# A change to a kernel

A Trainium2 kernel in raw Bass. Each change is traced through the code before it is run; then its result is given, and at the end why.

## The inputs

From the reference program:

~~~python
kernel_name = 'mk_lm_tower_d1_tok_ids1024_r4_7cb979'
~~~

The reference program's inputs, by name, type and shape:

~~~text
x: int32 [32, 128]
L0_tok_level_emb: float32 [32, 256]
L0_attn_w_in: float32 [512, 256]
L0_attn_b_in: float32 [512]
L0_attn_w_dt: float32 [256, 256]
L0_attn_b_dt: float32 [256]
L0_attn_A_log: float32 [256, 16]
L0_attn_w_B: float32 [16, 256]
L0_attn_b_B: float32 [16]
L0_attn_w_C: float32 [16, 256]
L0_attn_b_C: float32 [16]
L0_attn_D: float32 [256]
L0_attn_w_out: float32 [256, 256]
L0_attn_b_out: float32 [256]
L0_attn_gamma: float32 [256]
L0_attn_beta: float32 [256]
L0_ffn_router_w: float32 [8, 256]
L0_ffn_w1: float32 [8, 256, 1024]
L0_ffn_w2: float32 [8, 1024, 256]
~~~

## The kernel

This version passes the check below. Parts that the changes do not touch are left out, as marked.

~~~python
import concourse.bass as bass
from concourse import mybir
from contextlib import ExitStack
BATCH, SEQ = 32, 128
NTOK = BATCH * SEQ
LEVELS = 32
HID = 256
STATE = 16
FFN = 1024
EXPERTS = 8
TOPK = 2
CAP = max(1, int(1.25 * NTOK / EXPERTS * TOPK))
TOK_SCALE = 0.15
EPS = 1e-5
P = 128
GCH = P // STATE
GROUPS = HID // GCH
CHUNK = 512
NCHUNK = NTOK // CHUNK
TILES = CHUNK // P
COPIES = 4 * LEVELS
COMBOS = 3 * LEVELS
PAIRS = CHUNK // 2
PG = GROUPS // 2
NPAIR = NTOK // 2
TAB_UP = 8.0
ARG_UP = 256.0
ARG_MAX = 240.0
TT = 256
REGION = TOPK * CAP
DUMMY_ROW = EXPERTS * REGION
FR = 3
FTILES = (TOPK * NTOK + EXPERTS * (TT - 1)) // TT
NROWS = DUMMY_ROW + TT
XW = HID + EXPERTS + 1
INIT_PARTS = 9
DROP = 1.0e6
X_UP = 16.0
W_UP = 64.0
H_UP = 16.0
def channel_order():
    order = []
    for half in range(2):
        for row in range(P):
            strip, block, e = row // 32, (row % 32) // GCH, row % GCH
            order.append(half * P + (4 * block + strip) * GCH + e)
    return order
def program(nc, x_tok, level_emb, w_inT, b_in, w_dtT, b_dt, a_log, w_BT, b_B, w_CT, b_C, d_skip,
            w_outT, b_out, gamma, beta, router_wT, w1, w2, out):
    f32, bf16, f16, i32 = mybir.dt.float32, mybir.dt.bfloat16, mybir.dt.float16, mybir.dt.int32
    ALU, ACT, AX = mybir.AluOpType, mybir.ActivationFunctionType, mybir.AxisListType
    ctx = ExitStack()
    with ctx:
        def sb(name, shape, dt=f32):
            return ctx.enter_context(nc.sbuf_tensor(name, shape, dt))
        def ps(name, shape, dt=f32):
            return ctx.enter_context(nc.psum_tensor(name, shape, dt))
        def sem(name):
            return ctx.enter_context(nc.semaphore(name))
        level_dram = nc.dram_tensor("level_scratch", [2, BATCH, SEQ // 2], f16, kind="Internal").ap()
        code_dram = nc.dram_tensor("code_scratch", [BATCH, SEQ // 2], f16, kind="Internal").ap()
        rows_dram = nc.dram_tensor("dispatch_rows", [NROWS, XW], f32, kind="Internal").ap()
        WSEC = 2 * FFN
        weights = sb("weights", [P, EXPERTS * 4 * WSEC], f16)
        W1H, W1L, W2H, W2L = range(4)
        def wsec(e, which, at, n):
            return weights[:, bass.ds((e * 4 + which) * WSEC + at, n)]
        scratch = weights[:, 4 * 4 * WSEC:].bitcast(f32)
        T_N = HID * STATE
# ... lines 70 to 72 left out
        QUARTERS = 4
        QN, QG = T_N // QUARTERS, PG // QUARTERS
# ... lines 75 to 87 left out
        def part(phase, n, dt=f32):
            words = n if dt in (f32, i32) else n // 2
            at = used[phase]
            used[phase] += words
            assert used[phase] <= arena_n
            a = arena[:, at:at + words]
            return a if dt == f32 else a.bitcast(dt)
        SC, SDX, SCB, SZ, SRB, SHB = [0] + [P + k * HID for k in range(5)]
        NSMALL = P + 5 * HID
        SMALL_AT = (0, SDX, SZ, NSMALL)
# ... lines 98 to 107 left out
        ARING, CRING = 4, 4
# ... lines 109 to 116 left out
        PIECE = FFN // 2
        PIECES = 8
# ... lines 119 to 126 left out
        SEGS = 2 * CHUNK // SEQ
        def segs(t):
            return t.rearrange("p (s k) -> p s k", s=SEGS)
        def slot_of(n, at_first, later):
            return n % at_first if n < PG else n % later
        def last_user(n, at_first, later):
            mine = slot_of(n, at_first, later)
            return next((m for m in range(n - 1, -1, -1) if slot_of(m, at_first, later) == mine), None)
        def ring_slot(n):
            return ring[slot_of(n, RING0, RING)]
        def even_part(n):
            return ring_slot(n)[:, 0:CHUNK]
        def odd_part(n):
            return ring_slot(n)[:, CHUNK:]
        def both_parts(n, j):
            return ring_slot(n).rearrange("p (two q k) -> p two q k", two=2, q=2)[:, :, j, :]
        def aslot(n):
            return a_slots[slot_of(n, ARING0, ARING)]
        def caslot(n):
            return ca_slots[slot_of(n, CRING0, CRING)]
        rows4 = sb("rows4", [P, TILES, HID])
        x2T = [x.rearrange("p (j c t) -> p j c t", j=2, c=2) for x in (spare[:, 1536:2048], spare[:, 2048:2560])]
        payload = [sb("payload", [P, TILES, XW]), spare[:, 0:TILES * XW].rearrange("p (j w) -> p j w", j=TILES)]
        x_hi = [pay[:, :, 0:HID].bitcast(f16)[:, :, 0:HID] for pay in payload]
# ... lines 151 to 161 left out
        wo = sb("wo", [P, 2, HID])
        rw = sb("rw", [P, 2, EXPERTS])
        segmask = sb("segmask", [P, TILES * EXPERTS])
        row_base = sb("row_base", [P, EXPERTS])
# ... lines 166 to 171 left out
        def tmp(parts, *dims):
            n = 1
            for d in dims:
                n *= d
            at = pro_at[0]
            pro_at[0] += n
            assert pro_at[0] <= 2 * WSEC
            return pro[0:parts, at:at + n]
# ... lines 180 to 188 left out
        NP = HID + 2 * STATE
# ... lines 190 to 209 left out
        NE = EXPERTS
# ... lines 211 to 228 left out
        REGION_TILES = REGION // TT
        FIRST_LATE = 3
        LATE_PER_STEP = 4
        STARTS = [0] * FIRST_LATE + [PIECES // LATE_PER_STEP * k + 6 for k in range(EXPERTS - FIRST_LATE)]
        PEELED = 5
        LEAST_TILES = FR * PEELED + 3
        MAX_TILES = FTILES + STARTS[-1]
        FT = -(-MAX_TILES // FR) * FR + FR
# ... lines 237 to 241 left out
        def row(n):
            at = row_at[0]
            row_at[0] += n
            assert row_at[0] <= 2 * CHUNK
            return v_sb[0:1, at:at + n]
# ... lines 247 to 249 left out
        cnt, n8, nt, ntc, begin, steps_ = row(2 * NE), row(NE), row(NE), row(NE), row(NE), row(NE)
        ex, bel, rw1, rw2 = row(FT), row(FT), row(FT), row(FT)
        real, ex2 = row(FT), row(FT)
        tile_expert = sb("tile_expert", [1, FT], i32)
        tile_row = sb("tile_row", [1, FT], i32)
        tile_count = sb("tile_count", [1, 1], i32)
        tgate = [part(1, 2) for k in range(FR)]
        gate = [part(1, 2) for k in range(FR)]
        tok_i = [part(1, 2, i32) for k in range(FR)]
        bank = [ps(f"bank{k}", [P, CHUNK]) for k in range(4)]
        zbank = bank[0]
        misc = ps("misc", [P, CHUNK])
        abank, cbank, bbank = bank[0], bank[1:3], [bank[3], misc]
        ybank = ps("ybank", [P, CHUNK])
        pre = ps("pre", [P, TILES * HID])
        xTp16 = misc[:, :].bitcast(f16).rearrange("p (l c t) -> p l c t", l=2, c=2)
        def item_bank(kind, n, k):
            return bbank[b_at[kind, n, k] % 2]
        def logit_bank(cp):
            return item_bank("L", cp, 0)[:, 0:TILES * NE].rearrange("p (j e) -> p j e", e=NE)
        def count_bank(cp):
            return item_bank("N", cp, 0)[:, 0:2 * P].rearrange("p (k f) -> p k f", k=2)[:, :, 0:TILES * 2 * NE]
        yb = [ybank, pre[:, 0:CHUNK], pre[:, CHUNK:2 * CHUNK]]
        ld_tok, ld_emb, ld_w, ld_p, ld_a, ld_d, ld_g = [sem(f"ld_{k}") for k in ("tok", "emb", "w", "p", "a", "d", "g")]
        consts = sem("consts")
        consts2 = sem("consts2")
        rows_init = sem("rows_init")
        vstep = sem("vstep")
        lev_out, lev_back = sem("lev_out"), sem("lev_back")
        p_var, p_std, p_x0, p_x0T, p_x0Ts, p_xs, p_x, p_z, p_xsT, p_xsTs, p_dbc, p_abs, p_exp = [
            sem(f"p_{k}") for k in ("var", "std", "x0", "x0T", "x0Ts", "xs", "x", "z", "xsT", "xsTs", "dbc", "abs", "exp")]
        p_zc, p_ez, p_eA, p_dtx, p_shift, p_before, p_hot, onehot_ready = [
            sem(f"p_{k}") for k in ("zc", "ez", "eA", "dtx", "shift", "before", "hot", "onehot")]
        ident_ready = sem("ident_ready")
        q_arg, q_decay, q_val, q_hi, q_own, q_before, q_bval, q_bhi, s_val, s_hi = [
            sem(f"q_{k}") for k in ("arg", "decay", "val", "hi", "own", "before", "bval", "bhi", "sval", "shi")]
        slots_clear = sem("slots_clear")
        ac_ready, b_table_ready, s_ready, small_pool = sem("ac_ready"), sem("b_table"), sem("s_ready"), sem("small_pool")
        a_ready, a_copied, ca_ready, ca_copied = sem("a_ready"), sem("a_copied"), sem("ca_ready"), sem("ca_copied")
        b_ready, scan_done, sum_done, v_done = sem("b_ready"), sem("scan_done"), sem("sum_done"), sem("v_done")
        even_v, even_p, odd_p = sem("even_v"), sem("even_p"), sem("odd_p")
        pre_ready, hb_ready, var1, std1, t1_ready, h_ready = [
            sem(k) for k in ("pre_ready", "hb_ready", "var1", "std1", "t1_ready", "h_ready")]
        var2, std2, nrm2, x2_ready, hi_ready, logit_taken = [
            sem(k) for k in ("var2", "std2", "nrm2", "x2_ready", "hi_ready", "logit_taken")]
        hot_ready, cnt_taken, route_done, h_stored = [
            sem(k) for k in ("hot_ready", "cnt_taken", "route_done", "h_stored")]
        scattered = [sem(f"scattered{k}") for k in range(2)]
        w_loaded = [sem(f"w_loaded{k}") for k in range(4)]
        w_hi, w_lo = sem("w_hi"), sem("w_lo")
        tiles_ready, scan_phase_over = sem("tiles_ready"), sem("scan_phase_over")
        f_in = [sem(f"f_in{k}") for k in range(FR)]
        f_tp, f_xT, f_h, f_g, f_hi, f_lo, f_y, f_tg, f_gate, f_meta, f_ys, f_out = [
            sem(f"f_{k}") for k in ("tp", "xT", "h", "g", "hi", "lo", "y", "tg", "gate", "meta", "ys", "out")]
        STEPS = (NCHUNK + 3) * PG
        NG = NCHUNK * PG
        T_SUM = 4
        L_STEP, N_STEP = 41, 45
        AFTER_A = (("C", 0, 0), ("Z", 9, 0), ("Z", 15, 1), ("T", 39, 0), ("T", 40, 1))
        AFTER_B = (("L", L_STEP, 0), ("N", N_STEP, 0))
        def after_decay(n):
            return [(kind, (n - at) // PG, k) for kind, at, k in AFTER_A
                    if (n - at) % PG == 0 and 0 <= (n - at) // PG < NCHUNK]
        def after_input(n):
            return [(kind, (n - at) // PG, k) for kind, at, k in AFTER_B
                    if (n - at) % PG == 0 and 0 <= (n - at) // PG < NCHUNK]
        A_ORDER = [item for n in range(STEPS) for item in ([("A", n, 0)] if n < NG else []) + after_decay(n)]
        B_ORDER = [("B", 0, 0)] + [item for n in range(STEPS)
                                   for item in ([("B", n + 1, 0)] if n + 1 < NG else []) + after_input(n)]
        a_at = {item: k for k, item in enumerate(A_ORDER)}
        b_at = {item: k for k, item in enumerate(B_ORDER)}
        VEC_EVEN = [4, 9, 14]
        POOL_EVEN = [g for g in range(PG) if g not in VEC_EVEN]
        def evens(group_list, n):
            c, g = divmod(n, PG)
            return len(group_list) * c + sum(1 for k in group_list if k < g)
        S_GATE, S_STATS1, S_GAMMA, S_H = (23, 7), (12, 14, 16, 18), 19, 26
        S_STATS2, S_NORM2, S_LOW = 28, 35, 46
        S_CHOOSE, S_PLACE = 2 * (L_STEP - PG) + 3, 2 * (N_STEP - PG) + 3
        A_STD1, A_STD2, A_NORM2, A_HIGH = 23, 34, 39, 42
        T_PROJECT, T_BASE = (9, 11, 13, 15), 23
        EARLY_CHUNKS = 6
        PER_CHUNK = FIRST_LATE * PIECES // EARLY_CHUNKS
        def piece_slot(k):
            return 4 + 7 * k
        def early_pieces(c):
            return [PER_CHUNK * (c - 1) + k for k in range(PER_CHUNK)] if 1 <= c <= EARLY_CHUNKS else []
        def late_pieces(i):
            t = FIRST_LATE * PIECES + LATE_PER_STEP * i
            return list(range(t, min(t + LATE_PER_STEP, EXPERTS * PIECES)))
        def pieces_before(i):
            return PIECES * sum(1 for s_ in STARTS if s_ <= i)
        def piece_stage(t):
            if t < FIRST_LATE * PIECES:
                return stage[:, (t % 2) * PIECE:(t % 2 + 1) * PIECE]
            return late_stage[t % 4]
        def wait(eng, s, n):
            if not isinstance(n, int) or n > 0:
                eng.wait_ge(s, n)
        def chunks(body):
            for c in range(NCHUNK + 3):
                body(c, c < NCHUNK, 1 <= c <= NCHUNK, 2 <= c <= NCHUNK + 1)
        def tile_steps(eng, *parts):
            count = eng.value_load(tile_count[0:1, 0:1], min_val=LEAST_TILES, max_val=MAX_TILES)
            for i in range(FR * PEELED):
                for part_, _ in parts:
                    part_(i // FR, i % FR)
            with eng.Fori(PEELED, -(-MAX_TILES // FR)) as m:
                for u in range(FR):
                    for part_, tiles_ahead in parts:
                        with eng.If(count > FR * m + u + tiles_ahead):
                            part_(m, u)
                        eng.end_ifs()
        def ahead(m, u, k):
            return FR * (m + (u + k) // FR) + (u + k) % FR, (u + k) % FR, m + (u + k) // FR
        block = ctx.enter_context(nc.Block())
        @block.sync
        def _(sp_):
# ... lines 368 to 389 left out
            dma(wo[:, :, :], w_outT.rearrange("(c p) n -> p c n", p=P)).then_inc(ld_g, 16)
            dma(rw[:, :, :], router_wT.rearrange("(c p) n -> p c n", p=P)).then_inc(ld_g, 16)
            sp_.wait_ge(lev_out, 32)
            dma(lev_all.rearrange("p two k -> p (two k)"),
# ... lines 394 to 402 left out
            def load_piece(t):
                early = t < FIRST_LATE * PIECES
                wait(sp_, w_lo, t - 1 if early else t - 3)
                e, k = divmod(t, PIECES)
                dst = piece_stage(t)
                if k < 4:
                    src = w1[bass.ds(e, 1), (k // 2) * P:(k // 2 + 1) * P, (k % 2) * PIECE:(k % 2 + 1) * PIECE]
                    dma(dst, src.rearrange("e p n -> p (e n)")).then_inc(w_loaded[t % 4], 16)
                else:
                    src = w2[bass.ds(e, 1), (k - 4) * 2 * P:(k - 3) * 2 * P, :].rearrange("e (j p) n -> p (e j) n", p=P)
                    dma(dst.rearrange("p (j n) -> p j n", j=2), src).then_inc(w_loaded[t % 4], 16)
            def store_h(cp):
                sp_.wait_ge(h_ready, TILES * cp + TILES)
                rows = out[bass.ds(cp * CHUNK, CHUNK), :].rearrange("(j p) n -> p j n", p=P)
                dma(rows, rows4[:, :, :]).then_inc(h_stored, 16)
            def body(c, main, prev, prev2):
                for q in range(GROUPS):
                    if main:
                        for k, t in enumerate(early_pieces(c)):
                            if q == max(piece_slot(k - 1), 0):
                                load_piece(t)
                    if prev and q == S_H + 1:
                        store_h(c - 1)
            chunks(body)
            for k in range(2):
                sp_.wait_ge(scattered[k], 16 * TILES * NCHUNK)
            sp_.wait_ge(tiles_ready, 1)
            sp_.wait_ge(scan_phase_over, 3)
            def load_x(i, s, first):
                if not first:
                    sp_.wait_ge(f_tp, i - FR + 1)
                    sp_.wait_ge(f_meta, i - FR + 1)
                row = sp_.value_load(tile_row[0:1, bass.ds(i, 1)], min_val=0, max_val=DUMMY_ROW)
                dma(x_in[s], rows_dram[bass.ds(row, TT), :].rearrange("(s p) w -> p s w", p=P)).then_inc(f_in[s], 16)
# ... lines 437 to 440 left out
            def step(m, u):
                load_x(FR * (m + 1) + u, u, False)
                if isinstance(m, int):
                    for t in late_pieces(FR * m + u + 1):
                        load_piece(t)
            tile_steps(sp_, (step, 2))
        @block.gpsimd
        def _(pool):
            g = nc.gpsimd
            n = [0]
            def link(ins):
                ins.then_inc(consts, 1)
                n[0] += 1
                pool.wait_ge(consts, n[0])
            def diag(t, last=False):
                link(g.memset(t[:, :], 0.0))
                link(g.affine_select(out=t[:, :], in_=t[:, :], compare_op=ALU.not_equal, fill=1.0, base=0,
                                     pattern=[[-1, P]], channel_multiplier=1))
# ... lines 459 to 510 left out
            DQ = QN // STATE
            def input_own(k):
                pool.wait_ge(p_dtx, 1)
                wait(pool, q_bval, k)
                g.tensor_tensor(b_own.rearrange(grid, n=STATE),
                                tmps[3][0:COMBOS, k * DQ:(k + 1) * DQ].unsqueeze(2).to_broadcast([COMBOS, DQ, STATE]),
                                dbc[0:COMBOS, HID:HID + STATE].unsqueeze(1).to_broadcast([COMBOS, DQ, STATE]),
                                ALU.mult).then_inc(q_own, 1)
# ... lines 519 to 525 left out
            def mul_even(c, g_):
                n_ = PG * c + g_
                pool.wait_ge(scan_done, n_ + 1)
                pool.wait_ge(ca_copied, n_ + 1)
                g.tensor_tensor(segs(even_part(n_))[:, :, 1:], segs(odd_part(n_))[:, :, 0:SEQ // 2 - 1],
                                segs(caslot(n_))[:, :, 1:], ALU.mult).then_inc(even_p, 1)
            def clear_later_slots():
                pool.wait_ge(ac_ready, QUARTERS)
                pool.wait_ge(b_table_ready, QUARTERS)
                pool.wait_ge(onehot_ready, 8)
                for k in range(RING0, RING):
                    g.memset(segs(ring[k][:, 0:CHUNK])[:, :, 0:1], 0.0)
                for k in range(ARING0, ARING):
                    g.memset(segs(a_slots[k])[:, :, 0:1], 0.0)
                pool.drain().then_inc(slots_clear, 1)
            def mul_odd(c, g_):
                n_ = PG * c + g_
                pool.wait_ge(scan_done, n_ + 1)
                if g_ == 0:
                    pool.wait_ge(a_copied, a_at["C", c, 0] + 1)
                if g_ in VEC_EVEN:
                    pool.wait_ge(even_v, evens(VEC_EVEN, n_) + 1)
                else:
                    pool.wait_ge(even_p, evens(POOL_EVEN, n_) + 1)
                pair = odd_part(n_).rearrange("p (q k) -> p q k", q=2)
                g.tensor_tensor(pair, pair, c_sb[c % 2].unsqueeze(1).to_broadcast([P, 2, PAIRS]), ALU.mult).then_inc(odd_p, 1)
            def send(cp, j, k):
                if j == 0 and k == 0:
                    pool.wait_ge(route_done, cp + 1)
                    pool.wait_ge(rows_init, 16 * (2 * INIT_PARTS + 1))
                g.indirect_dma_start(
                    out=rows_dram, out_offset=bass.IndirectOffsetOnAxis(slot_i[cp % 2][:, j, k:k + 1], 0),
                    in_=payload[cp % 2][:, j, :], in_offset=None, bounds_check=last_row,
                    oob_is_err=False).then_inc(scattered[cp % 2], 16)
            def body(c, main, prev, prev2):
                pairs = [(j, k) for j in range(TILES) for k in range(TOPK)]
                for g_ in range(PG):
                    if main:
                        if c == 0 and g_ == PG - 1:
                            clear_later_slots()
                        if g_ in POOL_EVEN:
                            mul_even(c, g_)
                        mul_odd(c, g_)
                        if c == 0 and g_ in (3, 7):
                            input_own(g_ // QG + 2)
                    if c >= 3 and g_ % 2 == 1:
                        send(c - 3, *pairs.pop(0))
            chunks(body)
            def step(m, u):
# ... lines 575 to 579 left out
                pool.reg_add(sums_sent, sums_sent, 32)
                pool.wait_ge(h_stored, 16 * NCHUNK)
                for k in range(2):
                    g.indirect_dma_start(
# ... lines 584 to 588 left out
            for k in range(2):
                pool.wait_ge(scattered[k], 16 * TILES * NCHUNK)
            pool.wait_ge(f_out, sums_sent)
        @block.scalar
        def _(act):
            A = nc.scalar.activation
# ... lines 595 to 602 left out
            LOW = slice(2 * LEVELS, COPIES)
            def decay_quarter(k):
                act.wait_ge(q_arg, k + 1)
                wait(act, q_val, k - 1)
                wait(act, q_bval, k - 1)
                A(decay[k % 2], ac_val[k % 2], ACT.Exp, scale=-1.0 / ARG_UP).then_inc(q_decay, 1)
            def high_quarter(k):
                act.wait_ge(q_val, k + 1)
                wait(act, ac_ready, k)
                A(ac_hi, ac_val[k % 2], ACT.Copy).then_inc(q_hi, 1)
            def high_input(k):
                act.wait_ge(q_bval, k + 1)
                A(bh_table[:, k * QN:(k + 1) * QN], b_val[k % 2], ACT.Copy).then_inc(q_bhi, 1)
            def high_small(k):
                act.wait_ge(s_val, k + 1)
                if k:
                    act.wait_ge(small_pool, 4)
                cols = slice(SMALL_AT[k], SMALL_AT[k + 1])
                A(small_h[LOW, cols], small[LOW, cols], ACT.Copy).then_inc(s_hi, 1)
# ... lines 622 to 638 left out
            def decay_a(c, g):
                n_ = PG * c + g
                act.wait_ge(a_ready, a_at["A", n_, 0] + 1)
                if n_ == PG:
                    act.wait_ge(slots_clear, 1)
                before = last_user(n_, ARING0, ARING)
                if before is not None:
                    act.wait_ge(scan_done, before + 1)
                A(segs(aslot(n_))[:, :, 1:], segs(abank[:, :])[:, :, 1:], ACT.Exp, scale=-1.0 / ARG_UP).then_inc(a_copied, 1)
            def copy_ca(c, g):
                n_ = PG * c + g
                act.wait_ge(ca_ready, n_ + 1)
                before = last_user(n_, CRING0, CRING)
                if before is not None:
                    if before % PG in VEC_EVEN:
                        act.wait_ge(even_v, evens(VEC_EVEN, before) + 1)
                    else:
                        act.wait_ge(even_p, evens(POOL_EVEN, before) + 1)
                A(caslot(n_), cbank[n_ % 2][:, :], ACT.Copy).then_inc(ca_copied, 1)
            def copy_c(c):
                wait(act, odd_p, PG * (c - 1))
                act.wait_ge(a_ready, a_at["C", c, 0] + 1)
                A(c_sb[c % 2], abank[:, 0:PAIRS], ACT.Copy).then_inc(a_copied, 1)
            def copy_z(c, half):
                act.wait_ge(a_ready, a_at["Z", c, half] + 1)
                wait(act, v_done, 2 * c + half)
                A(z_sb, abank[:, :], ACT.Copy, scale=1.0 / (TAB_UP * TAB_UP)).then_inc(a_copied, 1)
            def copy_turned(cp, k):
                act.wait_ge(a_ready, a_at["T", cp, k] + 1)
                if cp:
                    act.wait_ge(b_ready, b_at["L", cp - 1, 0] + 1)
                A(x2T[k], abank[:, :].rearrange("p (j c t) -> p j c t", j=2, c=2), ACT.Copy).then_inc(a_copied, 1)
            def weight_hi(t):
                act.wait_ge(w_loaded[t % 4], 16 * (t // 4 + 1))
                e, k = divmod(t, PIECES)
                which, at = (W1H, k * PIECE) if k < 4 else (W2H, (k - 4) * PIECE)
                A(wsec(e, which, at, PIECE), piece_stage(t), ACT.Copy, scale=W_UP).then_inc(w_hi, 1)
# ... lines 676 to 717 left out
            chunks(body)
            act.wait_ge(sum_done, 8 * NCHUNK)
            act.drain().then_inc(scan_phase_over, 1)
            A(nrm[:, 1, :], nrm[:, 0, :], ACT.Gelu)
            act.wait_ge(scan_phase_over, 3)
            def take_x(i, s, m):
                act.wait_ge(f_in[s], 16 * (m + 1))
                e = act.value_load(tile_expert[0:1, bass.ds(i, 1)], min_val=0, max_val=NE - 1)
                wait(act, f_gate, i - FR + 1)
                A(tgate[s][:, :].unsqueeze(2), x_in[s][:, :, bass.ds(HID + e, 1)], ACT.Tanh, scale=0.5).then_inc(f_tg, 1)
                act.wait_ge(f_tp, i + 1)
                wait(act, f_h, 4 * (i - FR + 1))
                A(x_T[s], xTp16, ACT.Copy).then_inc(f_xT, 1)
            def activate(i, s):
                for b in range(4):
                    act.wait_ge(f_h, 4 * i + b + 1)
                    wait(act, f_lo, 4 * (i - 1) + b + 1)
                    A(g_sb[b], bank[b][:, :], ACT.Gelu, scale=1.0 / (X_UP * W_UP)).then_inc(f_g, 1)
                    act.wait_ge(f_g, 4 * i + b + 1)
                    if b == 0:
                        wait(act, f_y, i - FR + 1)
                    A(h_hi[s][:, 2 * b:2 * b + 2, :], g_sb[b].rearrange("p (j t) -> p j t", j=2), ACT.Copy,
                      scale=H_UP).then_inc(f_hi, 1)
# ... lines 741 to 744 left out
            def step(m, u):
                i1, s1, _ = ahead(m, u, 1)
                i2, s2, m2 = ahead(m, u, 2)
                activate(i1, s1)
                take_x(i2, s2, m2)
                if isinstance(m, int):
                    for t in late_pieces(FR * m + u):
                        weight_hi(t)
            tile_steps(act, (step, 1))
        @block.vector
        def _(dve):
            v = nc.vector
            n = [0]
            def done(ins):
                ins.then_inc(vstep, 1)
                n[0] += 1
            def after():
                dve.wait_ge(vstep, n[0])
            def link(ins):
                done(ins)
                after()
# ... lines 766 to 826 left out
            DQ = QN // STATE
            LOW = slice(2 * LEVELS, COPIES)
            def decay_argument(k):
                wait(dve, q_hi, k - 1)
                link(v.tensor_tensor(ac_val[k % 2].rearrange(grid, n=STATE),
                                     expA[:, k * QN:(k + 1) * QN].rearrange(grid, n=STATE),
                                     dt_up[:, k * DQ:(k + 1) * DQ].unsqueeze(2).to_broadcast([COPIES, DQ, STATE]), ALU.mult))
                v.tensor_scalar(ac_val[k % 2], ac_val[k % 2], ARG_UP * ARG_MAX, None, ALU.min).then_inc(q_arg, 1)
            def decay_out(k):
                dve.wait_ge(q_decay, k + 1)
                v.tensor_tensor(ac_val[k % 2][LOW, :].rearrange(grid, n=STATE), decay[k % 2][LOW, :].rearrange(grid, n=STATE),
                                c_up[LOW, :].unsqueeze(1).to_broadcast([2 * LEVELS, DQ, STATE]), ALU.mult).then_inc(q_val, 1)
            def ac_to_table(k):
                dve.wait_ge(q_hi, k + 1)
                v.scalar_tensor_tensor(ac_table[:, k * QN:(k + 1) * QN], ac_hi, low_copy[:, :], ac_val[k % 2], ALU.mult,
                                       ALU.add).then_inc(ac_ready, 1)
            def input_before(k):
                wait(dve, q_bhi, k - 1)
                done(v.tensor_tensor(b_val[k % 2].rearrange(grid, n=STATE),
                                     before_q[:, k * DQ:(k + 1) * DQ].unsqueeze(2).to_broadcast([COMBOS, DQ, STATE]),
                                     before_q[:, HID:HID + STATE].unsqueeze(1).to_broadcast([COMBOS, DQ, STATE]), ALU.mult))
            def input_decayed(k):
                dve.wait_ge(q_decay, k + 1)
                after()
                done(v.tensor_tensor(b_val[k % 2], b_val[k % 2], decay[k % 2][0:COMBOS, :], ALU.mult))
            def input_pair(k):
                dve.wait_ge(q_own, k + 1)
                after()
                v.tensor_tensor(b_val[k % 2], b_val[k % 2], b_own, ALU.add).then_inc(q_bval, 1)
            def input_to_table(k):
                dve.wait_ge(q_bhi, k + 1)
                cols = slice(k * QN, (k + 1) * QN)
                v.tensor_tensor(bl_table[:, cols], b_val[k % 2], bh_table[:, cols], ALU.subtract).then_inc(b_table_ready, 1)
            def small_to_table(k):
                dve.wait_ge(s_hi, k + 1)
                cols = slice(SMALL_AT[k], SMALL_AT[k + 1])
                v.scalar_tensor_tensor(small_table[:, cols], small_h[LOW, cols], low_copy[LOW, :], small[LOW, cols], ALU.mult,
                                       ALU.add).then_inc(s_ready, 1)
            def set_marks(part_):
                ks = slice(0, PAIRS) if part_ == 0 else slice(PAIRS, NPAIR)
                UP = slice(0, 2 * LEVELS)
                done(v.tensor_scalar(two_marks[:, ks], lev_all[UP, 1, ks], lvl_id[UP, :], None, ALU.is_equal))
                for two in range(2):
                    v.tensor_scalar(split_marks[:, two, ks], lev_all[LOW, two, ks], lvl_id[LOW, :], None,
                                    ALU.is_equal).then_inc(onehot_ready, 1)
                v.tensor_scalar(pair_marks[:, ks], code_all[:, ks], pair_id[:, :], None, ALU.is_equal).then_inc(onehot_ready, 1)
                after()
                v.scalar_tensor_tensor(two_marks[:, ks], lev_all[UP, 0, ks], lvl_id[UP, :], two_marks[:, ks], ALU.is_equal,
                                       ALU.add).then_inc(onehot_ready, 1)
            def table_op(q):
                k, at = q // 8 + 1, q % 8
                if k < QUARTERS:
# ... lines 879 to 888 left out
                    if at == 5:
                        input_to_table(k)
                    if at == 6 and k + 1 < QUARTERS:
                        decay_argument(k + 1)
                if q == 3:
# ... lines 894 to 936 left out
            def scan(c, g):
                n_ = PG * c + g
                dve.wait_ge(a_copied, a_at["A", n_, 0] + 1)
                dve.wait_ge(b_ready, b_at["B", n_, 0] + 1)
                before = last_user(n_, RING0, RING)
                if before is not None:
                    dve.wait_ge(sum_done, before // 2 + 1)
                v.tensor_tensor_scan(odd_part(n_), aslot(n_), item_bank("B", n_, 0)[:, :], 0.0, ALU.mult, ALU.add).then_inc(scan_done, 1)
            def mul_even(c, g):
                n_ = PG * c + g
                dve.wait_ge(scan_done, n_ + 1)
                dve.wait_ge(ca_copied, n_ + 1)
                v.tensor_tensor(segs(even_part(n_))[:, :, 1:], segs(caslot(n_))[:, :, 1:],
                                segs(odd_part(n_))[:, :, 0:SEQ // 2 - 1], ALU.mult).then_inc(even_v, 1)
            def gate_z(c, half):
                dve.wait_ge(sum_done, 8 * c + 4 * half + 4)
                dve.wait_ge(a_copied, a_at["Z", c, half] + 1)
                wait(dve, pre_ready, 4 * c)
                halves = "p (two k) -> p two k"
                v.tensor_tensor(v_sb[:, half * CHUNK:(half + 1) * CHUNK].rearrange("p (k two) -> p two k", two=2),
                                ybank[:, :].rearrange(halves, two=2), z_sb.rearrange(halves, two=2), ALU.mult).then_inc(v_done, 1)
            def weight_lo(t):
                dve.wait_ge(w_hi, t + 1)
                e, k = divmod(t, PIECES)
                hi, lo, at = (W1H, W1L, k * PIECE) if k < 4 else (W2H, W2L, (k - 4) * PIECE)
                v.scalar_tensor_tensor(wsec(e, lo, at, PIECE), piece_stage(t), W_UP, wsec(e, hi, at, PIECE), ALU.mult,
                                       ALU.subtract).then_inc(w_lo, 1)
            def stats(src, j):
                done(v.bn_stats(bn6[:, j, :], src))
            def aggregate():
                after()
                done(v.tensor_copy(carried[:, :], bn6[:, 0, 0:1]))
                for j in range(TILES):
                    done(v.bn_aggr(mv[:, j, :], bn6[:, j, :]))
            def variance(ready):
                after()
                v.tensor_scalar(nrm[:, 0, :], mv[:, :, 1], EPS, None, ALU.add).then_inc(ready, 1)
            def end_op(cp, q):
# ... lines 975 to 980 left out
                if q in (S_GAMMA, S_GAMMA + 1):
                    if q == S_GAMMA:
                        if cp:
                            dve.wait_ge(a_ready, a_at["T", cp - 1, 1] + 1)
                        after()
                    for j in range(2 * (q - S_GAMMA), 2 * (q - S_GAMMA) + 2):
# ... lines 987 to 1019 left out
            def first_max(src, k, i):
                m = top[:, k, :]
                if i == 0:
                    done(v.tensor_reduce(m, src, AX.X, ALU.max))
                elif i == 1:
                    done(v.tensor_tensor(eq[:, :, :], src, m.unsqueeze(2).to_broadcast([P, TILES, NE]), ALU.is_ge))
                elif i == 2:
                    done(v.tensor_tensor_scan(cs[:, :], segmask[:, :], eq[:, :, :].rearrange("p j e -> p (j e)"), 0.0,
                                              ALU.mult, ALU.add))
                else:
                    return v.scalar_tensor_tensor(hot[:, :, k, :], cs[:, :].rearrange("p (j e) -> p j e", e=NE), 1.0,
                                                  eq[:, :, :], ALU.is_equal, ALU.mult)
            def choose(cp, i):
                if i == 0:
                    dve.wait_ge(b_ready, b_at["L", cp, 0] + 1)
                    v.tensor_copy(lg[:, :, :], logit_bank(cp)).then_inc(logit_taken, 1)
                    return
                if i == 1:
# ... lines 1038 to 1059 left out
            CHOOSE_STEPS, PLACE_STEPS = 13, 12
            def place(cp, i):
                flat = "p j k e -> p j (k e)"
                if i == 0:
                    dve.wait_ge(b_ready, b_at["N", cp, 0] + 1)
                    v.tensor_copy(counts[:, :, :], count_bank(cp)).then_inc(cnt_taken, 1)
                    return
# ... lines 1067 to 1096 left out
            def routing(cp, q, odd):
                i = 2 * (q - S_CHOOSE) + odd
                if 0 <= i < CHOOSE_STEPS:
                    choose(cp, i)
                i = 2 * (q - S_PLACE) + odd
                if 0 <= i < PLACE_STEPS:
                    place(cp, i)
            def body(c, main, prev, prev2):
                for q in range(GROUPS):
                    if main and q % 2 == 0:
                        scan(c, q // 2)
                    if prev:
# ... lines 1109 to 1113 left out
                    if main:
                        if q % 2 == 1 and q // 2 in VEC_EVEN:
                            mul_even(c, q // 2)
                        if q == S_GATE[0]:
# ... lines 1118 to 1161 left out
            def low_half(i, s):
                for b in range(4):
                    dve.wait_ge(f_hi, 4 * i + b + 1)
                    if b == 0:
                        wait(dve, f_y, i - FR + 1)
                    pair = "p (j t) -> p j t"
                    v.scalar_tensor_tensor(h_lo[s][:, 2 * b:2 * b + 2, :], g_sb[b].rearrange(pair, j=2), H_UP,
                                           h_hi[s][:, 2 * b:2 * b + 2, :], ALU.mult, ALU.subtract).then_inc(f_lo, 1)
            def meta(i, s, m):
                back = 0.5 / (H_UP * W_UP)
                dve.wait_ge(f_tg, i + 1)
                wait(dve, f_ys, i - FR + 1)
                v.tensor_scalar(gate[s][:, :], tgate[s][:, :], back, back, ALU.mult, ALU.add).then_inc(f_gate, 1)
                dve.wait_ge(f_in[s], 16 * (m + 1))
                wait(dve, f_out, 32 * (i - FR + 1))
                v.tensor_copy(tok_i[s][:, :].unsqueeze(2), x_in[s][:, :, XW - 1:XW].bitcast(i32)).then_inc(f_meta, 1)
            def evacuate(i, s):
                dve.wait_ge(f_y, i + 1)
                dve.wait_ge(f_gate, i + 1)
                wait(dve, f_out, 32 * (i - FR + 1))
                last = None
                for k in range(2):
                    last = v.tensor_scalar(y_sb[s][:, k, :], yb[s][:, k * HID:(k + 1) * HID], gate[s][:, k:k + 1], None,
                                           ALU.mult)
                last.then_inc(f_ys, 1)
# ... lines 1187 to 1189 left out
            def next_tiles(m, u):
                i1, s1, _ = ahead(m, u, 1)
                i2, s2, m2 = ahead(m, u, 2)
                low_half(i1, s1)
                meta(i2, s2, m2)
            def this_tile(m, u):
                i, s, _ = ahead(m, u, 0)
                evacuate(i, s)
                if isinstance(m, int):
                    for t in late_pieces(FR * m + u):
                        weight_lo(t)
            tile_steps(dve, (next_tiles, 1), (this_tile, 0))
        @block.tensor
        def _(pe):
            mm = nc.tensor.matmul
            pe.wait_ge(ident_ready, 1)
            pe.wait_ge(p_x0, 1)
# ... lines 1207 to 1212 left out
            for k in range(2):
                last = mm(ybank[0:COPIES, 0:HID], rowsT[:, k, :], pro_w[:, k, 0:HID], start=(k == 0), stop=(k == 1))
            last.then_inc(p_xs, 1)
            for k in range(2):
                last = mm(zbank[0:COPIES, 0:HID], rowsT[:, k, :], pro_w[:, k, HID:], start=(k == 0), stop=(k == 1))
            last.then_inc(p_z, 1)
            pe.wait_ge(p_x, 1)
# ... lines 1220 to 1225 left out
            for k in range(2):
                last = mm(ybank[0:COPIES, 0:NP], rowsT[:, k, :], pro_p[:, k, :], start=(k == 0), stop=(k == 1))
            last.then_inc(p_dbc, 1)
            pe.wait_ge(consts2, 1)
            pe.wait_ge(p_dtx, 1)
            mm(bank[1][0:COMBOS, 0:HID], shift, tmps[3][0:LEVELS, :], start=True, stop=True)
            mm(bank[1][0:COMBOS, HID:HID + STATE], shift, dbc[0:LEVELS, HID:HID + STATE], start=True, stop=True).then_inc(p_shift, 1)
            UP, LOW = slice(0, 2 * LEVELS), slice(2 * LEVELS, COPIES)
            def pairs_of(c):
                return slice(c * PAIRS, (c + 1) * PAIRS)
            def tile_cols(c, j):
                return token_marks[:, c * CHUNK + j * P:c * CHUNK + (j + 1) * P]
            def small_cols(at, n):
                return small_table[:, at:at + n]
            def expand_ac(c, g):
                n_ = PG * c + g
                wait(pe, a_copied, a_at["A", n_, 0])
                wait(pe, ca_copied, n_ - 1)
                if g == 0 and c < 2:
                    pe.wait_ge(onehot_ready, 4 * (c + 1))
                if c == 0 and g % QG == 0:
                    pe.wait_ge(ac_ready, g // QG + 1)
                for j in range(2):
                    cols = slice((2 * g + j) * P, (2 * g + j + 1) * P)
                    half = slice(j * PAIRS, (j + 1) * PAIRS)
                    a_last = mm(abank[:, half], ac_table[UP, cols], two_marks[:, pairs_of(c)], start=True, stop=True)
                    c_last = mm(cbank[n_ % 2][:, half], ac_table[LOW, cols], split_marks[:, 0, pairs_of(c)], start=True, stop=True)
                    if j == 1:
                        a_last.then_inc(a_ready, 1)
                        c_last.then_inc(ca_ready, 1)
            def expand_c(c):
                if c == 0:
                    pe.wait_ge(s_ready, 1)
                wait(pe, a_copied, a_at["C", c, 0])
                mm(abank[:, 0:PAIRS], small_cols(SC, P), split_marks[:, 1, pairs_of(c)], start=True, stop=True).then_inc(a_ready, 1)
            def expand_z(c, half):
                if c == 0:
                    pe.wait_ge(s_ready, 3)
                wait(pe, a_copied, a_at["Z", c, half])
                mm(abank[:, :], small_cols(SZ + half * P, P), split_marks[:, :, pairs_of(c)], start=True, stop=True).then_inc(a_ready, 1)
            def bank_free(kind, n, k):
                at = b_at[kind, n, k]
                if at >= 2:
                    kind, n, k = B_ORDER[at - 2]
                    if kind == "B":
                        pe.wait_ge(scan_done, n + 1)
                    elif kind == "L":
                        pe.wait_ge(logit_taken, n + 1)
                    else:
                        pe.wait_ge(cnt_taken, n + 1)
            def expand_b(c, g):
                n_ = PG * c + g
                if c == 0 and g % QG == 0:
                    pe.wait_ge(b_table_ready, g // QG + 1)
                bank_free("B", n_, 0)
                for j in range(2):
                    cols = slice((2 * g + j) * P, (2 * g + j + 1) * P)
                    o = item_bank("B", n_, 0)[:, j * PAIRS:(j + 1) * PAIRS]
                    mm(o, bh_table[:, cols], pair_marks[:, pairs_of(c)], start=True, stop=False)
                    last = mm(o, bl_table[:, cols], pair_marks[:, pairs_of(c)], start=False, stop=True)
                last.then_inc(b_ready, 1)
            def sum_states(c, b):
                half, blk = b // 4, b % 4
                if blk == 0:
                    if c == 0 and b == 0:
                        pe.wait_ge(s_ready, 2)
                    wait(pe, v_done, 2 * c + half)
                    mm(ybank[:, :], small_cols(SDX + half * P, P), split_marks[:, :, pairs_of(c)], start=True, stop=False)
                    mm(ybank[:, 0:PAIRS], small_cols(SCB + half * P, P), split_marks[:, 0, pairs_of(c)], start=False, stop=False)
                g0 = PG * c + 2 * b
                pe.wait_ge(odd_p, g0 + 2)
                pe.wait_ge(even_p, evens(POOL_EVEN, g0 + 2))
                wait(pe, even_v, evens(VEC_EVEN, g0 + 2))
                for m in range(4):
                    last = mm(ybank[32 * m:32 * m + 32, :], sel[:, blk, :], both_parts(g0 + m // 2, m % 2), start=False,
                              stop=(blk == 3))
                last.then_inc(sum_done, 1)
            def project_out(cp, j):
                if j == 0:
                    pe.wait_ge(v_done, 2 * cp + 2)
                    wait(pe, h_ready, TILES * cp)
                o = pre[:, j * HID:(j + 1) * HID]
                for half in range(2):
                    at = half * CHUNK + j * P
                    mm(o, v_sb[:, at:at + P], wo[:, half, :], start=(half == 0), stop=False)
                mm(o, tile_cols(cp, j), small_cols(SRB, HID), start=False, stop=True).then_inc(pre_ready, 1)
            def row_base_terms(cp):
                pe.wait_ge(t1_ready, TILES * cp + TILES)
                for j in range(TILES):
                    last = mm(pre[:, j * HID:(j + 1) * HID], tile_cols(cp, j), small_cols(SHB, HID), start=True, stop=True)
                last.then_inc(hb_ready, 1)
            def turn_x2(cp, part_):
                wait(pe, a_copied, a_at["T", cp, part_])
                pe.wait_ge(x2_ready, TILES * cp + 2 * part_ + 2)
                for j in range(2):
                    for k in range(2):
                        at = j * HID + k * P
                        last = nc.tensor.transpose(abank[:, at:at + P], rows4[:, 2 * part_ + j, k * P:(k + 1) * P], ident[:, :])
                last.then_inc(a_ready, 1)
            def logits(cp):
                bank_free("L", cp, 0)
                pe.wait_ge(a_copied, a_at["T", cp, 1] + 1)
                for j in range(TILES):
                    for k in range(2):
                        last = mm(logit_bank(cp)[:, j, :], x2T[j // 2][:, j % 2, k, :], rw[:, k, :], start=(k == 0), stop=(k == 1))
                last.then_inc(b_ready, 1)
            def count_pairs(cp):
                bank_free("N", cp, 0)
                pe.wait_ge(hot_ready, cp + 1)
                oh = hot[:, :, :, :].rearrange("p j k e -> p (j k e)")
                mm(count_bank(cp)[:, 0, :], tri[:, :], oh, start=True, stop=True)
                mm(count_bank(cp)[:, 1, :], ones[:, :], oh, start=True, stop=True).then_inc(b_ready, 1)
            def body(c, main, prev, prev2):
                if prev and not prev2:
                    pe.wait_ge(ld_g, 48)
                for q in range(GROUPS):
                    g, odd = divmod(q, 2)
                    if prev:
                        for j in range(TILES):
                            if q == T_PROJECT[j]:
                                project_out(c - 1, j)
                        if q == T_BASE:
                            row_base_terms(c - 1)
                    if odd:
                        continue
                    n_ = PG * c + g
                    sums = main and g >= T_SUM and g % 2 == 0
                    if n_ == 0:
                        expand_ac(0, 0)
                        expand_c(0)
                        expand_ac(0, 1)
                        expand_b(0, 0)
                    if sums and c == 0:
                        sum_states(c, (g - T_SUM) // 2)
                    if n_ + 1 < NG:
                        expand_b(*divmod(n_ + 1, PG))
                    if n_ + 2 < NG:
                        expand_ac(*divmod(n_ + 2, PG))
                    for kind, cp, k in after_decay(n_ + 2):
                        if kind == "C":
                            expand_c(cp)
                        elif kind == "Z":
                            expand_z(cp, k)
                        else:
                            turn_x2(cp, k)
                    for kind, cp, k in after_input(n_):
                        if kind == "L":
                            logits(cp)
                        else:
                            count_pairs(cp)
                    if sums and c > 0:
                        sum_states(c, (g - T_SUM) // 2)
                    if prev and g < T_SUM and g % 2 == 0:
                        sum_states(c - 1, (g + PG - T_SUM) // 2)
            chunks(body)
            pe.drain().then_inc(scan_phase_over, 1)
            pe.wait_ge(scan_phase_over, 3)
            pe.wait_ge(tiles_ready, 1)
            pe.wait_ge(w_lo, pieces_before(0))
            def expert_of(i):
                return pe.value_load(tile_expert[0:1, bass.ds(i, 1)], min_val=0, max_val=NE - 1)
            def turn_rows(i, s, m):
                pe.wait_ge(f_in[s], 16 * (m + 1))
                wait(pe, f_xT, i)
                for k in range(2):
                    halves = x_in[s][:, k, 0:HID].bitcast(f16)
                    for l in range(2):
                        for c in range(2):
                            last = nc.tensor.transpose(xTp16[:, l, c, k * P:(k + 1) * P],
                                                       halves[:, l * HID + c * P:l * HID + (c + 1) * P], ident16[:, :])
                last.then_inc(f_tp, 1)
            def first_product(i, s):
                e = expert_of(i)
                pe.wait_ge(f_xT, i + 1)
                for j in range(8):
                    b = j // 2
                    if j % 2 == 0:
                        wait(pe, f_g, 4 * (i - 1) + b + 1)
                    o = bank[b][:, (j % 2) * TT:(j % 2 + 1) * TT]
                    for c in range(2):
                        at = c * FFN + j * P
                        wh, wl = wsec(e, W1H, at, P), wsec(e, W1L, at, P)
                        mm(o, wh, x_T[s][:, 0, c, :], start=(c == 0), stop=False)
                        mm(o, wh, x_T[s][:, 1, c, :], start=False, stop=False)
                        last = mm(o, wl, x_T[s][:, 0, c, :], start=False, stop=(c == 1))
                    if j % 2 == 1:
                        last.then_inc(f_h, 1)
            def second_product(i, s):
                e = expert_of(i)
                pe.wait_ge(f_lo, 4 * i + 4)
                wait(pe, f_ys, i - FR + 1)
                for k in range(2):
                    o = yb[s][:, k * HID:(k + 1) * HID]
                    for j in range(8):
                        hh, hl = h_hi[s][:, j, k * P:(k + 1) * P], h_lo[s][:, j, k * P:(k + 1) * P]
                        wh, wl = wsec(e, W2H, j * HID, HID), wsec(e, W2L, j * HID, HID)
                        mm(o, hh, wh, start=(j == 0), stop=False)
                        mm(o, hh, wl, start=False, stop=False)
                        last = mm(o, hl, wh, start=False, stop=(j == 7))
                last.then_inc(f_y, 1)
            turn_rows(0, 0, 0)
            first_product(0, 0)
            turn_rows(1, 1, 0)
            def next_tiles(m, u):
                i1, s1, _ = ahead(m, u, 1)
                i2, s2, m2 = ahead(m, u, 2)
                pe.wait_ge(w_lo, pieces_before(i1) if isinstance(m, int) else PIECES * EXPERTS)
                first_product(i1, s1)
                turn_rows(i2, s2, m2)
            def this_tile(m, u):
                i, s, _ = ahead(m, u, 0)
                second_product(i, s)
            tile_steps(pe, (next_tiles, 1), (this_tile, 0))
def kernel(**inputs):
# ... lines 1440 to 1457 left out
    for name, value in laid.items():
        value = np.ascontiguousarray(value)
        arrays[f"in_{name}"] = value
        args.append(nc.dram_tensor(f"in_{name}", value.shape, mybir.dt.from_np(value.dtype), kind="ExternalInput").ap())
    out = nc.dram_tensor("out_0", (NTOK + TT, HID), mybir.dt.float32, kind="ExternalOutput").ap()
# ... lines 1463 to 1466 left out
~~~

## The check

Each version is built for the chip and then run in the instruction-level simulator with its race detector on. The run must end, and the outputs must be finite and agree with the reference within bounds. A version can fail by a data race, a semaphore race, a deadlock, NaN or inf, wrong values, a read of memory that it has not written, or a refusal by the build. The simulator fills memory that was never written with NaN and refuses most reads of bytes that still belong to an earlier tile.

## Change 1, to the kernel above

~~~diff
--- before.py
+++ after.py
@@ -304,7 +304,7 @@
         STEPS = (NCHUNK + 3) * PG
         NG = NCHUNK * PG
         T_SUM = 4
-        L_STEP, N_STEP = 41, 45
+        L_STEP, N_STEP = 40, 45
         AFTER_A = (("C", 0, 0), ("Z", 9, 0), ("Z", 15, 1), ("T", 39, 0), ("T", 40, 1))
         AFTER_B = (("L", L_STEP, 0), ("N", N_STEP, 0))
         def after_decay(n):
@@ -1322,13 +1322,15 @@
                         at = j * HID + k * P
                         last = nc.tensor.transpose(abank[:, at:at + P], rows4[:, 2 * part_ + j, k * P:(k + 1) * P], ident[:, :])
                 last.then_inc(a_ready, 1)
-            def logits(cp):
-                bank_free("L", cp, 0)
-                pe.wait_ge(a_copied, a_at["T", cp, 1] + 1)
-                for j in range(TILES):
+            def logits(cp, part_):
+                if part_ == 0:
+                    bank_free("L", cp, 0)
+                pe.wait_ge(a_copied, a_at["T", cp, part_] + 1)
+                for j in (2 * part_, 2 * part_ + 1):
                     for k in range(2):
-                        last = mm(logit_bank(cp)[:, j, :], x2T[j // 2][:, j % 2, k, :], rw[:, k, :], start=(k == 0), stop=(k == 1))
-                last.then_inc(b_ready, 1)
+                        last = mm(logit_bank(cp)[:, j, :], x2T[part_][:, j % 2, k, :], rw[:, k, :], start=(k == 0), stop=(k == 1))
+                if part_ == 1:
+                    last.then_inc(b_ready, 1)
             def count_pairs(cp):
                 bank_free("N", cp, 0)
                 pe.wait_ge(hot_ready, cp + 1)
@@ -1357,6 +1359,8 @@
                         expand_b(0, 0)
                     if sums and c == 0:
                         sum_states(c, (g - T_SUM) // 2)
+                    if n_ % PG == (L_STEP + 1) % PG and 0 <= (n_ - L_STEP) // PG < NCHUNK:
+                        logits((n_ - L_STEP) // PG, 1)
                     if n_ + 1 < NG:
                         expand_b(*divmod(n_ + 1, PG))
                     if n_ + 2 < NG:
@@ -1370,7 +1374,7 @@
                             turn_x2(cp, k)
                     for kind, cp, k in after_input(n_):
                         if kind == "L":
-                            logits(cp)
+                            logits(cp, 0)
                         else:
                             count_pairs(cp)
                     if sums and c > 0:
~~~

### Trace

1. The hunks in order.
- `L_STEP` goes from 41 to 40. This moves the "L" items in `AFTER_B`, `B_ORDER` and `b_at` (so the bank parity in `bbank`), and `S_CHOOSE`.
- `logits(cp, part_)` is split. Part 0 does j = 0, 1 from `x2T[0]` and part 1 does j = 2, 3 from `x2T[1]`. `bank_free` runs in part 0 only, and the `b_ready` increment in part 1 only.
- The PE body gets a call of part 1, placed before `expand_b(n_+1)`.
- The old call becomes part 0, placed after `expand_b`, `expand_ac` and the `after_decay` items.

2. Constants. GCH = 8, GROUPS = 32, PG = 16, NCHUNK = 8, NG = 128, STEPS = 176. L items fall at n = 40, 56, ..., 152 and N items at n = 45, 61, ..., 157. `S_CHOOSE` becomes 2*24+3 = 51 (it was 53), and `S_PLACE` stays 61.

3. Does part 1 run exactly once per chunk? The condition is `n_ % PG == 9` and `0 <= (n_ - 40)//16 < 8`. n_ = 25 gives -1 and is refused. n_ = 41 gives 0, n_ = 105 gives 4, n_ = 153 gives 7, and n_ = 169 gives 8, refused. Part 0 comes from `after_input(n_)` at 40, 104 and 152 for the same chunks. That is eight of each, paired.

4. Does the order of `b_ready` increments still match `B_ORDER`? Around n = 40 the list reads B40 (from n = 39), B41, L0, B42, B43. PE at n_ = 40 issues `expand_b(41)` with its increment, then part 0 with none. At n_ = 41 it issues part 1 with its increment, then `expand_b(42)` with its own. The sequence is B41, L0, B42, as listed. Had part 1 come after `expand_b(42)`, DVE's wait of `b_at["L"]+1` could have been met by B42. The placement excludes that. No N item lies between residues 8 and 9. PE matmuls complete in program order, by the Trainium skill's TensorE page, so the count L adds also covers part 0.

5. Banks. Let L0 have index k. Then B41 is k-1, B42 is k+1 and B43 is k+2. L0 shares a bank with B40 and B43. Part 0 calls `bank_free("L")`, which looks at k-2 = B40 and waits `scan_done` 41, so scan(40) has finished reading. Part 1 writes the same bank with no wait of its own. Could anything have taken the bank between the parts? After part 0, PE at n_ = 40 issues only `sum_states` into `ybank`. At q = 19 and before n_ = 41, nothing reaches `bbank`. Nothing on another engine touches it until `b_ready` reaches L. B42 goes to the other bank after waiting on B41's scan (`scan_done` 42). B43 waits `logit_taken`.

6. Accumulation bits. Part 1 starts j = 2 with `start=True`, which clears the bits of the whole bank but not the data. The j = 0 and j = 1 groups have already ended with `stop` at k = 1, so nothing adds to them later. Interleaved matmuls go to other banks. The values of all four columns stand.

7. Tail. With B ended, the list is B126, N5, B127, L6, N6, L7, N7. L6 waits on N5 (`cnt_taken` 6), N6 on B127's scan, and L7 on L6 (`logit_taken` 7). N5 is taken by `place`, which belongs to an earlier DVE step. These waits all look backwards.

8. Operands. Is `x2T[0]` written when part 0 reads it? Part 0 waits `a_copied >= a_at["T", cp, 0] + 1`, and ACT's `copy_turned(cp, 0)` supplies that increment. Part 1 waits for T(cp, 1). `turn_x2(0, 0)` is issued at n_ = 37 and `turn_x2(0, 1)` at n_ = 38. At n_ = 39 `expand_ac(41)` already waits `a_copied` = `a_at["A", 41, 0]`, which lies after both T items. So for chunks still in the scan, neither new wait blocks. For cp = 7, T is issued at n_ = 149 and 150, and the waits at 152 and 153 carry the order.

9. Could the next `copy_turned` overwrite x2T too early? It waits `b_ready >= b_at["L", cp-1, 0] + 1`, raised by part 1's last matmul. Both parts have been read by then, including `x2T[0]` by part 0. Removing part 0's increment loses no guard.

10. Deadlock by the earlier `choose`. For cp = 0, q = 51 is chunk 2, q = 19, so DVE waits for L0 just after scan(41) at q = 18. PE must get through n_ = 40 and the head of n_ = 41. `expand_ac(42)` needs A41 and Z(2,0) copied. `copy_z(2,0)` needs `v_done` 4, given by `gate_z(1,1)` at q = 7 of chunk 2, already passed. `sum_states(2,2)` at n_ = 40 needs evens and odds through n = 37; DVE's share is n = 36 at q = 9. `project_out(1, j)` at q = 9 to 15 needs the same `v_done` 4. The work DVE may still owe at q = 19 is `mul_even(41)` and the gamma step of chunk 1. `row_base_terms(1)` uses the latter at q = 23, later on PE. Even 41 is needed by later sums and by `copy_ca` of a later ring user. Neither is upstream of L0.

11. The other side: PE at n_ = 42 waits `logit_taken` for B43. DVE takes the logits at q = 19, while scan(43) is at q = 22. Before scan(42) at q = 20 DVE needs B42, issued right after part 1 and dependent only on scan(41). No cycle closes.

12. `choose` now covers q = 51 to 57 (13 steps, two per q), and `place` starts at 61, so they stay disjoint. `choose(cp+1)` starts at 83, after `place(cp)`, which has waited for N(cp) in `b_ready`. So `hot` has been read by `count_pairs` before it is rewritten. `hot_ready` only comes earlier. Parts of body, choose, end_op and place are left out; their interleaving with `choose` two q earlier cannot be read in full. The printed steps order work by `after()`, which counts every `done` so far, so a shift does not weaken those waits. `S_LOW` = 46 remains before 51.

13. Weighing. The riskiest new access is part 1's write into the logit bank without `bank_free`. Part 0's `scan_done` wait and B43's `logit_taken` wait close it. The second risk, the increment order, is closed by the call standing before `expand_b(*divmod(n_ + 1, PG))`. What is left is the hidden DVE interleaving. The forecast is a pass.

Verdict before the run: it passes the check (chance of passing: 88 in 100).

### Result

The version passed the check. It also gave the right result on a Trainium2 chip.

## Why change 1 passed

A near version failed with a data race:

~~~text
PsumBankConflict: PSUM bank conflict (core 0): DVE READ(bank3) and the earlier PE WRITE(bank3) both use PSUM bank 3, partitions 0-31, and nothing orders them: the earlier instruction is PE instruction #498 and engine DVE is only synchronized with PE instructions through #490.
Prior Instruction I-6952 :  PE Matmult out=[dt.float32@bank3_set+24:[[512, 128], [1, 8]]] in=[dt.float32@rw_set+8:[[16, 128], [1, 8]], dt.float32@weights_set+20352:[[32768, 128], [1, 128]]] start_tensor_calc=False stop_tensor_calc=True tile_size=(128, 128) tile_position=(0, 0)  update:S[b_ready]++1
[cut]
~~~

From that version to this one:

~~~diff
--- before.py
+++ after.py
@@ -1360,4 +1360,6 @@
                     if sums and c == 0:
                         sum_states(c, (g - T_SUM) // 2)
+                    if n_ % PG == (L_STEP + 1) % PG and 0 <= (n_ - L_STEP) // PG < NCHUNK:
+                        logits((n_ - L_STEP) // PG, 1)
                     if n_ + 1 < NG:
                         expand_b(*divmod(n_ + 1, PG))
@@ -1376,6 +1378,4 @@
                         else:
                             count_pairs(cp)
-                    if n_ % PG == (L_STEP + 1) % PG and 0 <= (n_ - L_STEP) // PG < NCHUNK:
-                        logits((n_ - L_STEP) // PG, 1)
                     if sums and c > 0:
                         sum_states(c, (g - T_SUM) // 2)
~~~

The easiest thing to break is the order of the `b_ready` increments. With `L_STEP` = 40, `B_ORDER` runs B41, L0, B42, at indices 41, 42, 43. `choose` waits only for `b_at["L", cp, 0] + 1`, which is 43 for chunk 0. This version calls `logits((n_ - L_STEP) // PG, 1)` before `expand_b(*divmod(n_ + 1, PG))`, so the 43rd increment comes from the last logit matmul.

The near version made that call after `expand_b` and `expand_ac`. B42's increment could then meet the wait while half of the logits were unwritten.

Its message fits: the PE write at `bank3_set+24` is column group j = 3, its update is `b_ready`, and L0's even index selects `bank[3]`. From #490, four matmuls of `expand_ac` and four of part 1 reach #498, so #490 is likely B42's last matmul. The DVE instruction is not printed; it is likely the `v.tensor_copy(lg[:, :, :], logit_bank(cp))`.

The rule comes from the code: increments of a counted semaphore must follow the list that the waits index. The Trainium skill's TensorE page adds that matmuls complete in program order, so one increment on part 1's last matmul covers part 0 too. The bank stays reserved between the parts: part 0 calls `bank_free`, and B43, its next user, waits `logit_taken`.

The trace in hindsight. The forecast was right. Step 4 decided it and described the near version's fault exactly: with part 1 after `expand_b(42)`, B42 would meet the wait.

Step 5 has one false detail, "At q = 19 and before n_ = 41": n_ = 41 of chunk 2 is q = 18, and the only iteration between the parts is q = 17. Its conclusion stands.

Steps 10 and 12 rested partly on left-out lines of `body`, `choose`, `end_op` and `place`. The pass settles for the simulator that the earlier `choose` neither deadlocks nor races there; the chip run shows a right result.

To carry over. When work that raises a counted semaphore is split or moved among other producers on it, list the increments in issue order and compare them with the order from which the waits' indices are computed. Check also that the shared bank is reserved from the first part's write until the consumer has read it.
